# A change to a kernel

A Trainium2 kernel in raw Bass. Each change is traced through the code before it is run; then its result is given, and at the end why.

## The inputs

From the reference program:

~~~python
kernel_name = 'mk_flamingo_gated_d4_seqx_r4_73cd3e'
~~~

The reference program's inputs, by name, type and shape:

~~~text
x: float32 [16, 128, 256]
ctx_1024: float32 [16, 128, 256]
mask_BxSxS2_ik1: int32 [16, 128, 128]
g_xattn: float32 [4]
g_ffn: float32 [4]
L0_ffn_norm1_w: float32 [256]
L0_ffn_Wq: float32 [256, 256]
L0_ffn_Wk: float32 [256, 64]
L0_ffn_Wv: float32 [256, 64]
L0_ffn_Wo: float32 [256, 256]
L0_ffn_norm2_w: float32 [256]
L0_ffn_router_w: float32 [256, 8]
L0_ffn_router_b: float32 [8]
L0_ffn_W1: float32 [8, 256, 1024]
L0_ffn_b1: float32 [8, 1024]
L0_ffn_W2: float32 [8, 256, 1024]
L0_ffn_b2: float32 [8, 1024]
L0_ffn_W3: float32 [8, 1024, 256]
L0_ffn_b3: float32 [8, 256]
L1_xattn_Wq: float32 [256, 256]
L1_xattn_bq: float32 [256]
L1_xattn_Wk: float32 [256, 256]
L1_xattn_bk: float32 [256]
L1_xattn_Wv: float32 [256, 256]
L1_xattn_bv: float32 [256]
L1_xattn_Wo: float32 [256, 256]
L1_xattn_bo: float32 [256]
L1_ffn_sg_w: float32 [512, 256]
L1_ffn_su_w: float32 [512, 256]
L1_ffn_sd_w: float32 [256, 512]
L1_ffn_router_w: float32 [8, 256]
L1_ffn_routing_bias: float32 [8]
L1_ffn_wg: float32 [8, 512, 256]
L1_ffn_wu: float32 [8, 512, 256]
L1_ffn_wd: float32 [8, 256, 512]
L2_xattn_w_sim: float32 [768]
L2_xattn_b_sim: float32 [1]
L2_xattn_W_qv: float32 [1024, 256]
L2_xattn_b_qv: float32 [256]
L2_ffn_clip_x: float32 [1]
L2_ffn_clip_down: float32 [1]
L2_ffn_w_gate: float32 [704, 256]
L2_ffn_w_up: float32 [704, 256]
L2_ffn_w_down: float32 [256, 704]
L3_xattn_gamma: float32 [256]
L3_xattn_beta: float32 [256]
L3_ffn_Wg: float32 [4, 256]
L3_ffn_bg: float32 [4]
L3_ffn_Wi: float32 [1024, 256]
L3_ffn_Wo: float32 [256, 1024]
L3_ffn_A: float32 [4, 4, 256]
L3_ffn_B: float32 [4, 1024, 4]
~~~

## The kernel

This version passes the check below. Parts that the changes do not touch are left out, as marked.

~~~python
from contextlib import ExitStack
import numpy as np
import concourse.bass as bass
from concourse import mybir
ALU = mybir.AluOpType
ACT = mybir.ActivationFunctionType
AX = mybir.AxisListType.X
F32 = mybir.dt.float32
BF16 = mybir.dt.bfloat16
F32R = mybir.dt.float32r
I32 = mybir.dt.int32
U32 = mybir.dt.uint32
B, S, D = 16, 128, 256
P = 128
KD = D // P
T = B * S
NH, DH = 16, 16
NG = 4
LN_EPS = 1e-5
RMS_EPS = 1e-6
DECAY = 0.9
NEG_CAUSAL = -1e9
NEG_MASK = -9e15
BANK = 512
NB = 8
ROUND = 12582912.0
SLOTS = 256
WIDE, NARROW = 15, 9
ROUTED = WIDE + NARROW
CHUNKS = 2 * WIDE + NARROW
assert CHUNKS == (2 * T + 8 * (P - 1)) // P
TILE_KINDS = "BBSBBSBS" * 3
C_IDENT, C_DECAY, C_COS, C_SIN, C_CAUSAL, C_LESS, C_HEAD, C_IOTA, C_ROW, C_END = (
    0, 128, 256, 384, 512, 640, 768, 776, 792, 800)
def shape_constants():
    c = np.zeros((P, C_END), np.float32)
    t = np.arange(P)
    c[:, C_IDENT:C_IDENT + P] = np.eye(P)
    lag = t[None, :] - t[:, None]
    c[:, C_DECAY:C_DECAY + P] = np.where(lag >= 0, DECAY ** np.maximum(lag, 0).astype(np.float64), 0.0)
    half = D // 2
    power = 10000.0 ** (np.arange(half, dtype=np.float32) / np.float32(half)).astype(np.float64)
    theta = np.float32(1.0) / power.astype(np.float32)
    ang = t[:, None].astype(np.float32) * theta[None, :].astype(np.float32)
    c[:, C_COS:C_COS + half] = np.cos(ang.astype(np.float64))
# ... lines 46 to 52 stand in the diff
class Chain:
    def __init__(self, eng, sem):
        self.eng, self.sem, self.n = eng, sem, 0
    def step(self, ins):
        ins.then_inc(self.sem, 1)
        self.n += 1
    def wait(self):
        self.eng.wait_ge(self.sem, self.n)
def build(nc, I, out):
    top = ExitStack()
    names = {}
    layer_sems = []
    def sb_in(ctx, name, shape, dt=F32):
        return ctx.enter_context(nc.sbuf_tensor(name, shape, dt))
    def sem(name):
        names[name] = names.get(name, 0) + 1
        assert names[name] == 1, name
        handle = nc.alloc_semaphore(name=name)
        layer_sems.append(handle)
        return handle
    def end_layer():
        nc.clear_and_free_semaphores(list(layer_sems))
        nc.all_engine_barrier()
        layer_sems.clear()
    with top:
        X = sb_in(top, "X", [P, B, D])
        Z = sb_in(top, "Z", [P, B, D])
        CONST = sb_in(top, "CONST", [P, C_END])
        IDB = sb_in(top, "IDB", [P, P], BF16)
        GATES = sb_in(top, "GATES", [P, 8])
        STATS = sb_in(top, "STATS", [P, B, 6])
        MV = sb_in(top, "MV", [P, B, 2])
        RSTD = sb_in(top, "RSTD", [P, B])
        SMALL = sb_in(top, "SMALL", [P, 4, B])
        PS = top.enter_context(nc.psum_tensor("PS", [P, NB, BANK], F32))
        TOKENS = nc.dram_tensor("rows_by_token", (T, D), F32, kind="Internal").ap()
        YT = nc.dram_tensor("results_by_choice", (2 * T + CHUNKS * P, D), F32, kind="Internal").ap()
        ZT = None
        def new_zt(ctx):
            nonlocal ZT
            names["ZT"] = names.get("ZT", 0) + 1
            ZT = sb_in(ctx, f"ZT{names['ZT']}", [P, KD, T])
        IDENT = CONST[:, C_IDENT:C_IDENT + P]
        RND = sb_in(top, "RND", [P, 1])
        s_const = sem("const_loaded")
        s_ctx, s_ctxT = (nc.alloc_semaphore(name=n) for n in ("ctx_loaded", "ctxT_loaded"))
        context = ExitStack()
        CTX = sb_in(context, "CTX", [P, B, D])
        CTXT = sb_in(context, "CTXT", [P, KD, T])
        def stats(b, src):
            return nc.vector.bn_stats(STATS[:, b, :], src[:, b, :])
        def load():
            PARTS = 4
            s_x = [sem(f"x_loaded{n}") for n in range(PARTS)]
            s_xs, s_gate = sem("x_stats"), sem("gates_done")
            part = lambda n: slice(n * B // PARTS, (n + 1) * B // PARTS)
            with nc.Block() as block:
# ... lines 110 to 143 left out
        def layernorm(tag, rms=False, src=None, have_stats=False, turned=False, loads=()):
# ... lines 145 to 150 left out
            with nc.Block() as block:
# ... lines 152 to 216 left out
                def _(act):
# ... lines 218 to 220 left out
                    def normalise(h):
                        act.wait_ge(s_ok, h + 1)
                        for b in range(h * HB + 1, (h + 1) * HB, 2):
                            nc.scalar.activation(Z[:, b, :], src[:, b, :], ACT.Identity, bias=SMALL[:, 2, b:b + 1],
                                                 scale=RSTD[:, b:b + 1]).then_inc(s_za, 1)
# ... lines 226 to 329 left out
                        on_pool(pool)
        def cols_job(src, at, dst, c, n, bias=None):
            def empty(bank):
                target = dst[:, c, n * BANK:(n + 1) * BANK]
                if bias is None:
                    return nc.scalar.copy(target, bank)
                return nc.scalar.activation(target, bank, ACT.Identity, bias=bias[:, c:c + 1])
            return (src, at + c * P, P, None, "act", empty)
        def values_job(src, at, V, heads, n, r, bias=None):
            def empty(bank):
                target = V[:, n * (BANK // S) + r, :, 0:DH]
                rows = bank[:, 0:heads * DH].rearrange("p (h e) -> p h e", e=DH)
                if bias is None:
                    return nc.vector.tensor_copy(target, rows)
                return nc.vector.tensor_tensor(target, rows, bias.rearrange("p (h e) -> p h e", e=DH), ALU.add)
            return (src, at, heads * DH, r, "dve", empty)
        def decay_layer():
            with ExitStack() as c:
                SQ = sb_in(c, "l0x_SQ", [P, B, D])
                R = sb_in(c, "l0x_R", [P, B, D])
                s_sq, s_r, s_t, s_x, s_st = (sem(f"l0x_{n}") for n in ("sq", "r", "t", "x", "stats"))
                with nc.Block() as block:
                    @block.scalar
                    def _(act):
                        act.wait_ge(s_ctx, 16)
                        for j in range(B // 2):
                            nc.scalar.activation(SQ[:, 2 * j:2 * j + 2, :], CTX[:, 2 * j:2 * j + 2, :],
                                                 ACT.Square).then_inc(s_sq, 1)
                    @block.tensor
                    def _(pe):
                        for j in range(B // 2):
                            pe.wait_ge(s_sq, j + 1)
                            nc.tensor.matmul(PS[:, j, :], CONST[:, C_DECAY:C_DECAY + P], SQ[:, 2 * j:2 * j + 2, :],
                                             start=True, stop=True).then_inc(s_r, 1)
                    @block.vector
                    def _(dve):
                        def x_stats(j):
                            dve.wait_ge(s_x, j + 1)
                            for b in (2 * j, 2 * j + 1):
                                stats(b, X).then_inc(s_st, 1)
                        for j in range(B // 2):
                            two = slice(2 * j, 2 * j + 2)
                            dve.wait_ge(s_r, j + 1)
                            nc.vector.scalar_tensor_tensor(out=R[:, two, :],
                                                           in0=PS[:, j, :].rearrange("p (b d) -> p b d", b=2),
                                                           scalar=GATES[:, 0:1], in1=Z[:, two, :],
                                                           op0=ALU.mult, op1=ALU.mult).then_inc(s_t, 1)
                            if j >= 2:
                                x_stats(j - 2)
                        x_stats(B // 2 - 2)
                        x_stats(B // 2 - 1)
                    @block.gpsimd
                    def _(pool):
                        for j in range(B // 2):
                            two = slice(2 * j, 2 * j + 2)
                            pool.wait_ge(s_t, j + 1)
                            nc.gpsimd.tensor_tensor(X[:, two, :], X[:, two, :], R[:, two, :], ALU.add).then_inc(s_x, 1)
# ... lines 387 to 392 stand in the diff
                NM = sb_in(c, f"{tag}_NM", [P, ER, 8])
                RD = sb_in(c, f"{tag}_RD", [P, 2, NH])
                CM = sb_in(c, f"{tag}_CM", [P, 4, P], BF16)
                OS = sb_in(c, f"{tag}_OS", [P, BANK])
                names_ = ("cm", "kbd", "s", "max", "shifted", "exp", "turned", "pt", "pv", "rd", "ao", "clear", "os", "rows")
                (s_cm, s_kbd, s_s, s_max, s_shift, s_exp, s_turn, s_pt, s_pv, s_rd, s_ao, s_clear, s_os, s_row) = (
                    sem(f"{tag}_{n}") for n in names_)
                bank = lambda h, half: PS[:, 2 * (h % 2) + half, :]
                both = lambda h: PS[:, 2 * (h % 2):2 * (h % 2) + 2, :].rearrange("p u (g s) -> p (u g) s", s=P)
                TP = PS[:, 4:6, :].rearrange("p u n -> p (u n)")
                OT = PS[:, 6, :]
                O = PS[:, 7, :].rearrange("p (h e) -> p h e", e=32)
                STEPS = 2 * B
                with nc.Block() as block:
                    @block.gpsimd
                    def _(pool):
                        for h in range(STEPS):
                            b, chunk = h // 2, h % 2
                            if h >= KR:
                                pool.wait_ge(s_s, h - KR + 1)
                            nc.gpsimd.tensor_tensor(
                                KBD[:, h % KR, :, :],
                                KT[:, chunk, b * S:(b + 1) * S].rearrange("p (o s) -> p o s", o=1)
                                .broadcast_to([P, 4, S]),
                                CONST[:, C_HEAD:C_HEAD + 4].rearrange("p (h o) -> p h o", o=1)
                                .broadcast_to([P, 4, S]),
                                ALU.mult).then_inc(s_kbd, 1)
                    @block.tensor
                    def _(pe):
                        if causal:
                            pe.wait_ge(s_cm, 1)
                        def scores(h):
                            b, chunk = h // 2, h % 2
# ... lines 426 to 431 stand in the diff
                            for half in range(2):
                                rows = slice(64 * half, 64 * half + 64)
                                ins = nc.tensor.matmul(bank(h, half), QT[rows, chunk, b * S:(b + 1) * S],
# ... lines 435 to 441 stand in the diff
                                ins = nc.tensor.transpose(TP[:, n * P:(n + 1) * P],
                                                          E[:, h % ER, n * P:(n + 1) * P], IDENT)
                            ins.then_inc(s_turn, 1)
                        def values(h):
                            b, chunk = h // 2, h % 2
                            pe.wait_ge(s_pt, h + 1)
                            if h == 0:
                                pe.wait_ge(s_clear, 1)
                            if chunk == 0 and b >= 1:
                                pe.wait_ge(s_os, b)
                            for n in range(8):
                                head, slot, at = 8 * chunk + n, 2 * chunk + n // 4, 32 * (n % 4)
                                ins = nc.tensor.matmul(OT[at:at + DH + 1, slot * P:(slot + 1) * P],
                                                       V[:, b, head * groups // NH, :],
                                                       PT[:, h % PR, n * P:(n + 1) * P],
                                                       start=True, stop=True, skip_group_check=True)
                            ins.then_inc(s_pv, 1)
                        def turn_rows(b):
                            pe.wait_ge(s_os, b + 1)
                            if b >= 1:
                                pe.wait_ge(s_ao, b)
                            for slot in range(4):
                                ins = nc.tensor.transpose(PS[:, 7, slot * P:(slot + 1) * P],
                                                          OS[:, slot * P:(slot + 1) * P], IDENT)
                            ins.then_inc(s_row, 1)
                        for h in range(STEPS + 5):
                            if h < STEPS:
                                scores(h)
                            if h >= 6 and h % 2 == 0:
                                turn_rows((h - 6) // 2)
                            if 3 <= h < STEPS + 3:
                                turn(h - 3)
                            if 4 <= h < STEPS + 4:
                                values(h - 4)
                    @block.vector
                    def _(dve):
                        nc.vector.memset(OT, 0.0).then_inc(s_clear, 1)
                        if causal:
                            nc.vector.tensor_copy(
                                CM[:, :, :], CONST[:, C_CAUSAL:C_CAUSAL + P].rearrange("p (o s) -> p o s", o=1)
                                .broadcast_to([P, 4, P])).then_inc(s_cm, 1)
                        def largest(h):
                            dve.wait_ge(s_s, h + 1)
                            nc.vector.tensor_reduce(NM[:, h % ER, :], both(h), AX, ALU.max, negate=True).then_inc(s_max, 1)
                        def shift(h):
                            dve.wait_ge(s_max, h + 1)
# ... lines 488 to 495 stand in the diff
                            nc.vector.reciprocal(RD[:, b % 2, :], O[:, :, DH]).then_inc(s_rd, 1)
                        def norm(b):
                            dve.wait_ge(s_rd, b + 1)
                            nc.vector.tensor_tensor(
                                AO[:, b, :].rearrange("p (h e) -> p h e", e=DH), O[:, :, 0:DH],
                                RD[:, b % 2, :].rearrange("p (h o) -> p h o", o=1).broadcast_to([P, NH, DH]),
                                ALU.mult).then_inc(s_ao, 1)
                        for h in range(STEPS):
                            largest(h)
                            if h % 2 == 0 and h >= 6:
                                sums((h - 6) // 2)
                            shift(h)
                            if h % 2 == 0 and h >= 6:
                                norm((h - 6) // 2)
                        for b in range((STEPS - 8) // 2 + 1, B):
                            sums(b)
                            norm(b)
                    @block.scalar
                    def _(act):
                        def copy(h):
                            act.wait_ge(s_turn, h + 1)
                            if h >= PR:
                                act.wait_ge(s_pv, h - PR + 1)
                            nc.scalar.copy(PT[:, h % PR, :], TP).then_inc(s_pt, 1)
                        def columns(b):
                            act.wait_ge(s_pv, 2 * b + 2)
                            if b >= 1:
                                act.wait_ge(s_row, b)
                            nc.scalar.copy(OS[:, :], OT).then_inc(s_os, 1)
                        for h in range(STEPS + 4):
                            if 2 <= h < STEPS + 2:
                                copy(h - 2)
# ... lines 528 to 536 stand in the diff
                AO = sb_in(c, "l0a_AO", [P, B, D])
                with ExitStack() as c2:
                    V = sb_in(c2, "l0a_V", [P, B, NG, DH + 1])
                    QT = sb_in(c2, "l0a_QT", [P, KD, T])
                    KT = sb_in(c2, "l0a_KT", [P, KD, T])
                    with ExitStack() as c3:
                        W = sb_in(c3, "l0a_W", [P, KD, 2 * D + NG * DH])
                        XR = AO
                        with ExitStack() as c4:
                            ZS = sb_in(c4, "l0a_ZS", [P, B, 2, P])
                            TMP = sb_in(c4, "l0a_TMP", [P, 2, B, P])
                            N1 = sb_in(c4, "l0a_N1", [P, D])
                            CS = sb_in(c4, "l0a_CS", [P, 4, P])
                            RF = sb_in(c4, "l0a_RF", [P, 2, B])
                            s_w, s_n, s_st, s_var, s_sd, s_ok, s_cs, s_zs, s_za, s_p, s_xr, s_tr, s_td, s_ta = (
                                sem(f"l0a_{n}") for n in ("w", "norm_w", "steps", "var", "sd", "factors", "tables", "zs_dve",
                                                          "zs_act", "prod", "xr", "xr_turned", "zt_dve", "zt_act"))
                            with nc.Block() as block:
                                @block.sync
                                def _(sp):
                                    sp.dma_start(N1[:, :], I["norm1_rows"]).then_inc(s_n, 16)
                                    at = 0
                                    for w, n in (("L0_ffn_Wq", D), ("wk_rep", D), ("L0_ffn_Wv", NG * DH)):
                                        sp.dma_start(W[:, :, at:at + n],
                                                     I[w].rearrange("(k p) n -> p k n", p=P)).then_inc(s_w, 16)
                                        at += n
                                    sp.wait_ge(s_w, 48)
                                    sp.wait_ge(s_ctxT, 16)
                                HB = B // 2
                                half = lambda h: slice(h * HB, (h + 1) * HB)
                                apart = lambda b: X[:, b, :].rearrange("p (i two) -> p two i", two=2)
                                parity = lambda h, par: ZS[:, half(h), par, :]
                                table = lambda n: (CS[:, n, :].rearrange("p (o i) -> p o i", o=1)
                                                   .broadcast_to([P, HB, P]))
                                @block.vector
                                def _(dve):
                                    ch = Chain(dve, s_st)
                                    for b in range(B):
                                        ch.step(nc.vector.bn_aggr(MV[:, b, :], STATS[:, b, :]))
                                    ch.wait()
                                    nc.vector.tensor_scalar(SMALL[:, 0, :], MV[:, :, 1], LN_EPS, None, ALU.add).then_inc(s_var, 1)
                                    dve.wait_ge(s_n, 16)
                                    we = N1[:, :].rearrange("p (i two) -> p two i", two=2)
                                    for n, (tab, par) in enumerate(((C_COS, 0), (C_SIN, 1), (C_SIN, 0), (C_COS, 1))):
                                        nc.vector.tensor_tensor(CS[:, n, :], CONST[:, tab:tab + P], we[:, par, :],
                                                                ALU.mult).then_inc(s_cs, 1)
                                    dve.wait_ge(s_sd, 1)
                                    ch.step(nc.vector.reciprocal(RSTD[:, :], SMALL[:, 1, :]))
                                    ch.wait()
                                    ch.step(nc.vector.tensor_tensor(SMALL[:, 0, :], MV[:, :, 1], RSTD[:, :], ALU.mult))
                                    ch.wait()
                                    ch.step(nc.vector.tensor_tensor(SMALL[:, 0, :], SMALL[:, 0, :], RSTD[:, :], ALU.mult))
                                    ch.wait()
                                    nc.vector.tensor_scalar(SMALL[:, 0, :], SMALL[:, 0, :], RMS_EPS, None,
                                                            ALU.add).then_inc(s_var, 1)
                                    ch.step(nc.vector.scalar_tensor_tensor(out=SMALL[:, 2, :], in0=MV[:, :, 0], scalar=-1.0,
                                                                           in1=RSTD[:, :], op0=ALU.mult, op1=ALU.mult))
# ... lines 594 to 623 left out
                                def _(act):
# ... lines 625 to 628 left out
                                    for b in range(1, B, 2):
                                        nc.scalar.activation(ZS[:, b, :, :], apart(b), ACT.Identity, bias=RF[:, 1, b:b + 1],
                                                             scale=RF[:, 0, b:b + 1]).then_inc(s_za, 1)
# ... lines 632 to 645 left out
                        project("l0a_qkv", W[:, :, :], [ZT], lambda n: (
                            [cols_job(0, 0, QT, k, n) for k in range(KD)]
                            + [cols_job(0, D, KT, k, n) for k in range(KD)]
                            + [values_job(0, 2 * D, V, NG, n, r) for r in range(BANK // S)]), ones=V[:, :, :, DH],
# ... lines 650 to 697 left out
        def l1_tiles():
            for name, shape in (("V", [P, B, NH, DH + 1]), ("BC", [P, 2, KD]), ("WKV", [P, KD, 2 * D])):
# ... lines 700 to 713 left out
        class KeysValues:
# ... lines 715 to 737 left out
            def act(self, act, lo, hi):
                for u in range(lo, hi):
# ... lines 740 to 745 left out
                    else:
                        ins = nc.scalar.copy(l1["V"][:, n, :, 0:DH],
                                             self.bank(u)[:, 0:D].rearrange("p (h e) -> p h e", e=DH))
# ... lines 749 to 751 left out
        def l1_queries(QT, WO, BO):
            GR, GB = 4, 4
            with ExitStack() as c:
# ... lines 755 to 764 left out
                with nc.Block() as block:
# ... lines 766 to 815 left out
                    def _(act):
# ... lines 817 to 820 left out
                        def normalise(g):
                            act.wait_ge(s_ok, g + 1)
                            for b in range(GB * g, GB * (g + 1)):
                                nc.scalar.activation(Z[:, b, :], X[:, b, :], ACT.Identity, bias=SMALL[:, 2, b:b + 1],
                                                     scale=RSTD[:, b:b + 1]).then_inc(s_z, 1)
# ... lines 826 to 923 left out
        def top_two(s_chain_name, c, dve, SRC, M8, IX, IXF, OH, experts):
# ... lines 925 to 932 left out
            iota = CONST[:, C_IOTA:C_IOTA + experts].rearrange("p (o e) -> p o e", o=1).broadcast_to([P, B, experts])
            for k in range(2):
                c.step(nc.vector.tensor_tensor(
                    OH[:, k, :, :], iota,
                    IXF[:, :, k:k + 1].broadcast_to([P, B, experts]), ALU.is_equal))
            c.wait()
        def route(tag, RW, bias_rows, gating, gate, W12, ROWS, TAB, TE, weights, fill=None):
            E8 = 8
            with ExitStack() as c:
# ... lines 942 to 985 left out
                with nc.Block() as block:
# ... lines 987 to 1018 left out
                    def _(pool):
# ... lines 1020 to 1028 left out
                        for q in range(4):
                            pool.wait_ge(s_oa, q + 1)
                            nc.gpsimd.tensor_tensor(
                                OV[:, quarter(q), 1, :], OA[:, quarter(q), :],
                                CODE[:, quarter(q)].rearrange("p (n o) -> p n o", o=1).broadcast_to([P, QN, CH]),
                                ALU.mult).then_inc(s_oc, 1)
                    @block.scalar
                    def _(act):
# ... lines 1037 to 1039 left out
                        if gating == "softmax":
                            nc.scalar.activation(G[:, 0, :], G[:, 0, :], ACT.Exp).then_inc(s_a, 1)
                        else:
                            nc.scalar.activation(L[:, :, :], L[:, :, :], ACT.Exp, scale=-1.0).then_inc(s_a, 1)
# ... lines 1044 to 1052 left out
                    def _(dve):
                        c = Chain(dve, s_dve)
                        dve.wait_ge(s_log, 1)
                        ins = nc.vector.tensor_tensor(
                            L[:, :, :], logits,
                            bias_rows.rearrange("p (o e) -> p o e", o=1).broadcast_to([P, B, E8]), ALU.add)
# ... lines 1059 to 1118 left out
                        expert_row = lambda t, n: t.rearrange("p (o e) -> p o e", o=1).broadcast_to([P, n, t.shape[1]])
                        tile_col = lambda t, n: t.rearrange("p (t o) -> p t o", o=1).broadcast_to([P, t.shape[1], n])
# ... lines 1121 to 1137 left out
                        over_e = lambda t: t.rearrange("p (o e) -> p o e", o=1).broadcast_to([P, B, E8])
# ... lines 1139 to 1179 left out
                        row = lambda t, n: t.rearrange("p (o n) -> p o n", o=1).broadcast_to([P, QN, n])
                        col = lambda t, n: t.rearrange("p (n o) -> p n o", o=1).broadcast_to([P, QN, n])
# ... lines 1182 to 1186 left out
                        if weights.bias:
                            c.step(nc.vector.tensor_tensor(
                                weights.PICK[:, :, :],
                                CONST[:, C_ROW:C_ROW + 8].rearrange("p (o f) -> p o f", o=1).broadcast_to([P, NARROW, 8]),
# ... lines 1191 to 1244 left out
        def expert_tiles(tag, weights, TAB, fill=None, place=None):
# ... lines 1246 to 1248 left out
            RING = 4
# ... lines 1250 to 1270 left out
            with ExitStack() as c:
                UH = sb_in(c, f"{tag}_UH", [P, RING, KD, 2, P], F32R)
                UL = sb_in(c, f"{tag}_UL", [P, RING, KD, 2, P], F32R)
                DH = sb_in(c, f"{tag}_DH", [P, RING, D], F32R)
                DL = sb_in(c, f"{tag}_DL", [P, RING, D], F32R)
# ... lines 1276 to 1291 left out
                (s_uh, s_ul, s_dh, s_dl, s_turn, s_ch, s_cl, s_up_done, s_silu, s_hr, s_ht, s_hh, s_hl, s_y,
# ... lines 1293 to 1302 left out
                with nc.Block(no_gpsimd_drain=True) as block:
# ... lines 1304 to 1327 left out
                    def _(pe):
                        def turn(t):
# ... lines 1330 to 1336 left out
                            ins.then_inc(s_turn, 1)
                        def up(t, f):
# ... lines 1339 to 1357 left out
                            else:
# ... lines 1359 to 1364 left out
                                if bias:
                                    s = small_index(t)
                                    ins = nc.tensor.matmul(half, PICK[:, s, f:f + 1].broadcast_to([P, P]), BROW[:, :],
# ... lines 1368 to 1374 left out
                        def down(t, f):
# ... lines 1376 to 1382 left out
                            for r in range(R(t)):
                                for p, (h, w) in enumerate(((HH, DH), (HH, DL), (HL, DH))):
# ... lines 1385 to 1405 left out
                    def _(act):
# ... lines 1407 to 1415 left out
                        def down_high(n):
                            t, f = divmod(n, NF)
                            if 0 <= t < tiles:
# ... lines 1419 to 1422 left out
                                nc.scalar.copy(DH[:, f % RING, :], DN[:, t % 2, f, :]).then_inc(s_dh, 1)
# ... lines 1424 to 1446 left out
                        def cols_high(t):
                            act.wait_ge(s_turn, t + 1)
# ... lines 1449 to 1474 left out
                    def _(dve):
# ... lines 1476 to 1515 left out
                        def out_rows(t):
# ... lines 1517 to 1520 left out
                            nc.vector.tensor_tensor(
                                Y[:, t % 2, 0:R(t), :], yb(t),
                                BD[:, t % 2, :].rearrange("p (o d) -> p o d", o=1).broadcast_to([P, R(t), D]),
# ... lines 1524 to 1541 left out
                    def _(pool):
                        def gather(t):
                            if t >= 2:
                                pool.wait_ge(s_turn, t - 1)
# ... lines 1546 to 1562 left out
                        for t in range(tiles):
                            for f in range(NF):
                                pool.wait_ge(s_dh, count(t, f) + 1)
                                nc.gpsimd.tensor_tensor(DL[:, f % RING, :], DN[:, t % 2, f, :],
                                                        DH[:, f % RING, :].bitcast(F32), ALU.subtract).then_inc(s_dl, 1)
# ... lines 1568 to 1574 left out
        class Combine:
            RING = 8
# ... lines 1577 to 1605 left out
        def l0_moe():
# ... lines 1607 to 1612 left out
            with ExitStack() as c1:
# ... lines 1614 to 1616 left out
                with ExitStack() as c2:
# ... lines 1618 to 1626 left out
                    with nc.Block() as block:
# ... lines 1628 to 1641 left out
                        def _(pool):
                            nc.gpsimd.memset(l1["V"][:, :, :, DH], 1.0).then_inc(s_one, 1)
# ... lines 1644 to 1699 left out
        class SharedExpert:
            def __init__(self, c, tag, FF, gate):
                self.FF, self.gate = FF, gate
                self.UH, self.UL = (sb_in(c, f"{tag}_U{n}", [P, KD, 2, FF], F32R) for n in "HL")
                self.DH, self.DL = (sb_in(c, f"{tag}_D{n}", [P, FF // P, D], F32R) for n in "HL")
            def run(self, tag, lo, hi, split=None, on_sp=None, combine=None):
                UH, UL, DH, DL = self.UH, self.UL, self.DH, self.DL
# ... lines 1707 to 1709 left out
                with ExitStack() as c:
# ... lines 1711 to 1724 left out
                    with nc.Block() as block:
# ... lines 1726 to 1730 left out
                        def _(pe):
                            def down(n):
                                for r in range(R):
# ... lines 1734 to 1742 left out
                                    passes = [(h, w, f) for f in range(NF) for h, w in ((HH, DH), (HH, DL), (HL, DH))]
# ... lines 1744 to 1766 left out
                        def _(act):
# ... lines 1768 to 1778 left out
                            if split:
                                for k in range(KD):
                                    nc.scalar.copy(UH[:, k, :, :], split[0][:, k, :, :]).then_inc(s_wh, 1)
                                nc.scalar.copy(DH[:, :, :], split[1][:, :, :]).then_inc(s_wh, 1)
# ... lines 1783 to 1793 left out
                        def _(dve):
# ... lines 1795 to 1810 left out
                            if split:
# ... lines 1812 to 1816 left out
                                nc.vector.tensor_tensor(DL[:, :, :], split[1][:, :, :], DH[:, :, :].bitcast(F32),
# ... lines 1818 to 1846 left out
        def rows_softmax(tag, QT, extra_col, E, NMAX, mask=None, scale=1.0):
            with ExitStack() as c:
                RS = sb_in(c, f"{tag}_RS", [P, 2, B])
                LG = sb_in(c, f"{tag}_LG", [P, 4, S]) if mask else None
                s_s, s_max, s_exp, s_u, s_rec, s_e, s_m = (
                    sem(f"{tag}_{n}") for n in ("scores", "max", "exp", "extra", "recip", "softmax", "masked"))
                W = S + (1 if extra_col else 0)
                with nc.Block() as block:
                    @block.tensor
                    def _(pe):
                        for b in range(B):
                            if b >= 4:
                                pe.wait_ge(s_exp, b - 3)
# ... lines 1860 to 1869 left out
                    def _(dve):
                        for b in range(B):
# ... lines 1872 to 1875 left out
                            if mask:
                                if b >= 4:
                                    dve.wait_ge(s_exp, b - 3)
                                nc.vector.scalar_tensor_tensor(out=LG[:, b % 4, :], in0=logits, scalar=scale,
# ... lines 1880 to 1885 left out
                            nc.vector.tensor_reduce(NMAX[:, b:b + 1], logits, AX, ALU.max,
                                                    negate=True).then_inc(s_max, 1)
                        dve.wait_ge(s_exp, B)
                        nc.vector.reciprocal(RS[:, 1, :], RS[:, 0, :]).then_inc(s_rec, 1)
                        dve.wait_ge(s_rec, 1)
                        nc.vector.tensor_tensor(
                            E[:, :, :], E[:, :, :],
                            RS[:, 1, :].rearrange("p (b o) -> p b o", o=1).broadcast_to([P, B, S]),
                            ALU.mult).then_inc(s_e, 1)
                    @block.scalar
                    def _(act):
                        for b in range(B):
                            act.wait_ge(s_max, b + 1)
                            src = LG[:, b % 4, :] if mask else PS[:, b % 4, 0:S]
                            nc.scalar.activation(E[:, b, :], src, ACT.Exp, bias=NMAX[:, b:b + 1],
                                                 accum_out=RS[:, 0, b:b + 1]).then_inc(s_exp, 1)
        def turn_squares(tag, E, ET):
            s_tr, s_ev = sem(f"{tag}_turned"), sem(f"{tag}_copied")
            with nc.Block() as block:
                @block.tensor
                def _(pe):
                    for b in range(B):
                        ins = nc.tensor.transpose(PS[:, b // 4, (b % 4) * S:(b % 4 + 1) * S], E[:, b, :], IDENT)
# ... lines 1909 to 1948 left out
        def l2_attention():
# ... lines 1950 to 1953 left out
            with ExitStack() as c:
# ... lines 1955 to 1959 left out
                E = sb_in(c, "l2a_E", [P, B, S])
# ... lines 1961 to 1964 left out
                NM = sb_in(c, "l2a_NM", [P, B])
# ... lines 1966 to 1975 left out
                (s_bq, s_st, s_var, s_sd, s_ok, s_zd, s_za, s_g, s_gc, s_tr, s_zt, s_zw, s_s, s_max, s_exp, s_rec,
# ... lines 1977 to 1989 left out
                with nc.Block() as block:
# ... lines 1991 to 1998 left out
                    def _(pe):
# ... lines 2000 to 2013 left out
                        def scores(b):
                            pe.wait_ge(s_zw, 2 * b + 2)
                            if b >= 1:
                                pe.wait_ge(s_exp, b)
# ... lines 2018 to 2021 left out
                        def turn_e(b):
# ... lines 2023 to 2025 left out
                            nc.tensor.transpose(ebank, E[:, b, :], IDENT).then_inc(s_etr, 1)
# ... lines 2027 to 2156 left out
                    def _(act):
# ... lines 2158 to 2160 left out
                        def normalise(b):
                            act.wait_ge(s_ok, 1 if b < HEAD else 2)
                            nc.scalar.activation(Z[:, b, :], X[:, b, :], ACT.Identity, bias=SMALL[:, 2, b:b + 1],
                                                 scale=RSTD[:, b:b + 1]).then_inc(s_za, 1)
                        def weighted(b):
                            act.wait_ge(s_zt, b + 1)
                            for k in range(KD):
                                nc.scalar.activation(ZW[:, k, tok(b)], ZT[:, k, tok(b)], ACT.Identity,
                                                     bias=WC[:, 1, k:k + 1], scale=WC[:, 2, k:k + 1]).then_inc(s_zw, 1)
                        def exponential(b):
                            act.wait_ge(s_max, b + 1)
                            nc.scalar.activation(E[:, b, :], sbank, ACT.Exp, bias=NM[:, b:b + 1],
                                                 accum_out=RS[:, 0, b:b + 1]).then_inc(s_exp, 1)
                        def scale(b):
                            act.wait_ge(s_rec, b + 1)
                            nc.scalar.mul(E[:, b, :], E[:, b, :], RS[:, 1, b:b + 1]).then_inc(s_sc, 1)
# ... lines 2177 to 2182 left out
                        def batt(g):
# ... lines 2184 to 2186 left out
                            nc.scalar.activation(BT[:, g % 2, :], small[0:GROUP, 0:S], ACT.Exp, bias=BR[:, g, 0:1],
# ... lines 2188 to 2206 left out
                        def next_normalise(n, lo, hi):
                            act.wait_ge(f2["s_ok"], n + 1)
                            act.wait_ge(s_bar, hi // GROUP)
                            for b in range(lo, hi):
                                nc.scalar.activation(Z[:, b, :], X[:, b, :], ACT.Identity, bias=SMALL[:, 2, b:b + 1],
                                                     scale=RSTD[:, b:b + 1]).then_inc(f2["s_z_act"], 1)
# ... lines 2213 to 2219 left out
                        for t in range(STEPS):
# ... lines 2221 to 2224 left out
                            if 2 <= t < B + 2:
                                scale(t - 2)
# ... lines 2227 to 2236 left out
                            if t == 4:
                                act.wait_ge(f2["s_loaded"], 48)
                                nc.scalar.activation(f2["CL"][:, :], f2["CL"][:, :], ACT.Exp,
                                                     scale=-1.0).then_inc(f2["s_clip_exp"], 1)
# ... lines 2241 to 2253 left out
                    def _(dve):
# ... lines 2255 to 2261 left out
                        def largest(b):
                            dve.wait_ge(s_s, b + 1)
                            nc.vector.tensor_reduce(NM[:, b:b + 1], sbank, AX, ALU.max, negate=True).then_inc(s_max, 1)
                        def recip(b):
                            dve.wait_ge(s_exp, b + 1)
# ... lines 2267 to 2270 left out
                        def best(g):
                            dve.wait_ge(s_max, GROUP * (g + 1))
                            dve.wait_ge(s_ld, 64)
                            nc.vector.tensor_scalar(MF[:, GROUP * g:GROUP * (g + 1)], NM[:, GROUP * g:GROUP * (g + 1)],
# ... lines 2275 to 2303 left out
                        def prepare(t):
# ... lines 2305 to 2341 left out
                            if t == 16:
                                nc.vector.tensor_tensor(
                                    f2["DG"][:, :, :],
                                    CONST[:, C_IDENT:C_IDENT + P].rearrange("p (o d) -> p o d", o=1).broadcast_to([P, KD, P]),
                                    WS[:, 0, NW2:].rearrange("p (k o) -> p k o", o=1).broadcast_to([P, KD, P]),
# ... lines 2347 to 2426 left out
        def l2_ffn():
            CL, SX, FS, SD, UPT, DNT = (f2[n] for n in ("CL", "SX", "FS", "SD", "UPT", "DNT"))
            NBLK, BT = T // BANK, BANK // P
            with ExitStack() as c:
# ... lines 2431 to 2457 left out
                with nc.Block() as block:
# ... lines 2459 to 2497 left out
                    def _(act):
                        def round_z(n):
                            if n >= 2:
                                act.wait_ge(s_zw, n - 1)
                            nc.scalar.activation(TZ[:, n % 2, :], zrows(n), ACT.Identity, scale=SX[:, 1:2],
# ... lines 2503 to 2510 left out
                        def silu(u):
# ... lines 2512 to 2515 left out
                            nc.scalar.activation(SG[0:m, u % 2, :], gate(u), ACT.Silu, scale=FS[0:m, ch:ch + 1]).then_inc(s_s, 1)
# ... lines 2517 to 2534 left out
                        for n in range(NBLK):
                            for q in range(4):
                                part = piece(H, n, q)
                                nc.scalar.activation(part, part, ACT.Identity, scale=SH[0:part.shape[0], 1:2],
# ... lines 2539 to 2620 left out
        def l3_attention():
            HEAD, PARTS = 4, 4
            PB = B // PARTS
            with ExitStack() as c:
# ... lines 2625 to 2627 left out
                E = sb_in(c, "l3a_E", [P, B, S])
                ET = sb_in(c, "l3a_ET", [P, B, S])
                NM = sb_in(c, "l3a_NM", [P, 2, B])
# ... lines 2631 to 2637 left out
                (s_gl, s_st, s_var, s_sd, s_ok, s_zd, s_za, s_ng, s_gb, s_tr, s_ztd, s_zta, s_s, s_max, s_sh, s_exp, s_rec,
# ... lines 2639 to 2645 left out
                def both(eng, b, even, odd):
                    eng.wait_ge(odd if b % 2 else even, b // 2 + 1)
                with nc.Block() as block:
# ... lines 2649 to 2655 left out
                    def _(pe):
                        def turn(b):
                            both(pe, b, s_zd, s_za)
                            if b >= 2:
                                both(pe, b - 2, s_ztd, s_zta)
# ... lines 2661 to 2663 left out
                        def scores(b):
                            pe.wait_ge(s_ng, b // PB + 1)
                            both(pe, b, s_ztd, s_zta)
                            if b >= 2:
                                pe.wait_ge(s_exp, b - 1)
# ... lines 2669 to 2673 left out
                        def turn_e(b):
                            pe.wait_ge(s_exp, b + 1)
                            if b >= 2:
                                pe.wait_ge(s_et, b - 1)
                            nc.tensor.transpose(ebank(b), E[:, b, :], IDENT).then_inc(s_etr, 1)
# ... lines 2679 to 2693 left out
                    def _(act):
# ... lines 2695 to 2697 left out
                        def normalise(b):
                            act.wait_ge(s_ok, 1 if b < HEAD else 2)
                            nc.scalar.activation(Z[:, b, :], X[:, b, :], ACT.Identity, bias=SMALL[:, 2, b:b + 1],
                                                 scale=RSTD[:, b:b + 1]).then_inc(s_za, 1)
# ... lines 2702 to 2704 left out
                        def exponential(b):
                            act.wait_ge(s_sh, b + 1)
                            nc.scalar.activation(E[:, b, :], sbank(b), ACT.Exp, bias=NM[:, 1, b:b + 1], scale=D ** -0.5,
                                                 accum_out=RS[:, 0, b:b + 1]).then_inc(s_exp, 1)
# ... lines 2709 to 2726 left out
                        for b in range(B):
                            nc.scalar.activation(Z[:, b, :], Y[:, b, :], ACT.Identity, bias=SMALL[:, 2, b:b + 1],
                                                 scale=RSTD[:, b:b + 1]).then_inc(s_hat, 1)
                    @block.gpsimd
                    def _(pool):
                        pool.wait_ge(s_gb, 1)
                        for b in range(B):
                            both(pool, b, s_zd, s_za)
# ... lines 2735 to 2740 left out
                    def _(dve):
# ... lines 2742 to 2753 left out
                        def largest(b):
                            dve.wait_ge(s_s, b + 1)
                            nc.vector.tensor_reduce(NM[:, 0, b:b + 1], sbank(b), AX, ALU.max, negate=True).then_inc(s_max, 1)
                            dve.wait_ge(s_max, b + 1)
                            nc.vector.tensor_scalar(NM[:, 1, b:b + 1], NM[:, 0, b:b + 1], D ** -0.5, None,
                                                    ALU.mult).then_inc(s_sh, 1)
                        def recip(b):
                            dve.wait_ge(s_exp, b + 1)
# ... lines 2762 to 2803 left out
        def l3_ffn():
# ... lines 2805 to 2808 left out
            RING, HELD = 6, 4
            RS = 2 * 32 + E4 * RK
            NG3 = E4 + E4 * RK
            with ExitStack() as c:
# ... lines 2813 to 2862 left out
                with nc.Block() as block:
# ... lines 2864 to 2975 left out
                    def _(act):
# ... lines 2977 to 2979 left out
                        def normalise(b):
                            act.wait_ge(s_ok, 1 if b < FIRST else 2)
                            nc.scalar.activation(Z[:, b, :], X[:, b, :], ACT.Identity, bias=SMALL[:, 2, b:b + 1],
                                                 scale=RSTD[:, b:b + 1]).then_inc(s_za, 1)
# ... lines 2984 to 2986 left out
                        def exponential(g):
                            act.wait_ge(s_lg, g + 1)
                            nc.scalar.activation(LG[:, group[g], :], LG[:, group[g], :], ACT.Exp).then_inc(s_ex, 1)
# ... lines 2990 to 3049 left out
                    def _(pool):
                        def diagonal(n):
# ... lines 3052 to 3054 left out
                            nc.gpsimd.tensor_tensor(
                                DG[:, n % 2, :, :],
                                IDENT.rearrange("p (o s) -> p o s", o=1).broadcast_to([P, R, P]),
                                RT[:, 1, n * R:(n + 1) * R].rearrange("p (b o) -> p b o", o=1).broadcast_to([P, R, P]),
# ... lines 3059 to 3077 left out
                    def _(dve):
                        ch = Chain(dve, s_st)
                        col = lambda v, n: v.rearrange("p (b o) -> p b o", o=1).broadcast_to([P, v.shape[1], n])
# ... lines 3081 to 3086 left out
                        def shifted(g):
                            v = group[g]
                            dve.wait_ge(s_l, 1 if g == 0 else 4)
                            ch.step(nc.vector.tensor_tensor(
                                LG[:, v, :], low[g][:, :, 0:E4],
                                BG[:, :].rearrange("p (o e) -> p o e", o=1).broadcast_to([P, v.stop - v.start, E4]), ALU.add))
# ... lines 3093 to 3114 left out
                        def choose(g):
# ... lines 3116 to 3120 left out
                            iota = CONST[:, C_IOTA:C_IOTA + E4].rearrange("p (o e) -> p o e", o=1).broadcast_to([P, nb, E4])
                            for k in range(2):
                                ch.step(nc.vector.tensor_tensor(
                                    OH[:, k, v, :], iota, IXF[:, v, k:k + 1].broadcast_to([P, nb, E4]), ALU.is_equal))
                            ch.wait()
                            for k in range(2):
                                ch.step(nc.vector.tensor_tensor(
                                    LW[:, k, v, :].rearrange("p b (e r) -> p b e r", e=E4),
                                    low[g][:, :, E4:].rearrange("p b (e r) -> p b e r", e=E4),
                                    OH[:, k, v, :].rearrange("p b (e o) -> p b e o", o=1).broadcast_to([P, nb, E4, RK]),
# ... lines 3131 to 3226 left out
def kernel(**inputs):
# ... lines 3228 to 3232 left out
    rows = lambda v: _np.ascontiguousarray(_np.broadcast_to(v.reshape(1, -1), (P, v.size)))
    cols = lambda v: v.reshape(-1, P).T
    arrays = {
# ... lines 3236 to 3243 left out
        "wk_rep": _np.repeat(a["L0_ffn_Wk"].reshape(D, NG, 1, DH), NH // NG, axis=2).reshape(D, D),
# ... lines 3245 to 3265 left out
    arrays["l0_b3_rows"] = _np.broadcast_to(a["L0_ffn_b3"][:, None, :], (8, P, D))
# ... lines 3267 to 3303 left out
~~~

## The check

Each version is built for the chip and then run in the instruction-level simulator with its race detector on. The run must end, and the outputs must be finite and agree with the reference within bounds. A version can fail by a data race, a semaphore race, a deadlock, NaN or inf, wrong values, a read of memory that it has not written, or a refusal by the build. The simulator fills memory that was never written with NaN and refuses most reads of bytes that still belong to an earlier tile.

## Change 1, to the kernel above

~~~diff
--- before.py
+++ after.py
@@ -46,7 +46,7 @@
     c[:, C_SIN:C_SIN + half] = np.sin(ang.astype(np.float64))
     c[:, C_CAUSAL:C_CAUSAL + P] = np.where(t[None, :] > t[:, None], NEG_CAUSAL, 0.0)
     c[:, C_LESS:C_LESS + P] = t[:, None] < t[None, :]
-    c[:, C_HEAD:C_HEAD + 4] = (t[:, None] % 64) // DH == np.arange(4)[None, :]
+    c[:, C_HEAD:C_HEAD + 4] = ((t[:, None] % 64) // DH == np.arange(4)[None, :]) * DH ** -0.5
     c[:, C_IOTA:C_IOTA + 16] = np.arange(16)[None, :]
     c[:, C_ROW:C_ROW + 8] = (t[:, None] % 64 - np.arange(8)[None, :]) / 8.0
     return c
@@ -387,6 +387,7 @@
         def attention_core(tag, QT, KT, V, AO, groups, causal):
             with ExitStack() as c:
                 ER, PR, KR = 4, 2, 3
+                SHIFTED = 7
                 KBD = sb_in(c, f"{tag}_KBD", [P, KR, 4, P])
                 E = sb_in(c, f"{tag}_E", [P, ER, 2 * BANK])
                 PT = sb_in(c, f"{tag}_PT", [P, PR, 2 * BANK])
@@ -426,6 +427,7 @@
                             pe.wait_ge(s_kbd, h + 1)
                             if h >= 2:
                                 pe.wait_ge(s_shift, h - 1)
+                                pe.wait_ge(s_exp, 2 * (h - 2) + 1)
                             if causal:
                                 for half in range(2):
                                     nc.tensor.matmul(bank(h, half), IDB[:, :], CM[:, :, :], start=True, stop=False)
@@ -435,7 +437,7 @@
                                                        KBD[rows, h % KR, :, :], start=not causal, stop=True)
                             ins.then_inc(s_s, 1)
                         def turn(h):
-                            pe.wait_ge(s_exp, h + 1)
+                            pe.wait_ge(s_exp, 2 * (h + 1))
                             if h >= 1:
                                 pe.wait_ge(s_pt, h)
                             for n in range(8):
@@ -488,8 +490,8 @@
                             if h >= ER:
                                 dve.wait_ge(s_turn, h - ER + 1)
                             nc.vector.tensor_tensor(
-                                E[:, h % ER, :].rearrange("p (g s) -> p g s", s=P), both(h),
-                                NM[:, h % ER, :].rearrange("p (g o) -> p g o", o=1).broadcast_to([P, 8, P]),
+                                E[:, h % ER, 0:SHIFTED * P].rearrange("p (g s) -> p g s", s=P), both(h)[:, 0:SHIFTED, :],
+                                NM[:, h % ER, 0:SHIFTED].rearrange("p (g o) -> p g o", o=1).broadcast_to([P, SHIFTED, P]),
                                 ALU.add).then_inc(s_shift, 1)
                         def sums(b):
                             dve.wait_ge(s_row, b + 1)
@@ -528,9 +530,14 @@
                             if h >= 4 and h % 2 == 0:
                                 columns((h - 4) // 2)
                             if h < STEPS:
+                                act.wait_ge(s_max, h + 1)
+                                if h >= ER:
+                                    act.wait_ge(s_turn, h - ER + 1)
+                                nc.scalar.activation(E[:, h % ER, SHIFTED * P:8 * P], both(h)[:, SHIFTED, :], ACT.Exp,
+                                                     bias=NM[:, h % ER, SHIFTED:8]).then_inc(s_exp, 1)
                                 act.wait_ge(s_shift, h + 1)
-                                nc.scalar.activation(E[:, h % ER, :], E[:, h % ER, :], ACT.Exp,
-                                                     scale=DH ** -0.5).then_inc(s_exp, 1)
+                                nc.scalar.activation(E[:, h % ER, 0:SHIFTED * P], E[:, h % ER, 0:SHIFTED * P],
+                                                     ACT.Exp).then_inc(s_exp, 1)
         def l0_attention():
             with ExitStack() as c:
                 new_zt(c)
~~~

### Trace

1. The hunks, in order.
   - `shape_constants`: the four `C_HEAD` columns become 0 or `DH ** -0.5` = 0.25 instead of 0 or 1.
   - `attention_core`: new Python name `SHIFTED = 7`.
   - PE `scores(h)`: extra wait `pe.wait_ge(s_exp, 2 * (h - 2) + 1)` for h >= 2.
   - PE `turn(h)`: threshold on `s_exp` goes from h+1 to 2(h+1).
   - DVE `shift(h)`: covers groups 0..6 of `both(h)`, columns 0..895 of `E[:, h % 4, :]`.
   - ACT loop: a narrow Exp from PSUM group 7 into E columns 896..1023 with bias from `NM`, then a wide Exp in place over columns 0..895 without the scale. Each increments `s_exp`.

2. Values. KBD is `KT * C_HEAD`, so the score matmul now gives 0.25·q·k. 0.25 is a power of two, so the scaling is exact in fp32. `largest` stores the negated maximum of the scaled scores, the narrow Exp computes exp(s + NM), and the wide one exp of the already shifted value. Both equal the former exp(0.25·(s - max)). In the causal case the mask CM is not scaled by 0.25 any more: a masked score sits near -1e9 instead of an effective -2.5e8, and both exponentials are 0. The only printed reader of `C_HEAD` is the KBD product. The values close.

3. Shapes and legality. `both(h)` is [128, 8, 128]; `both(h)[:, 7, :]` is [128, 128]. The output `E[:, h % ER, 896:1024]` is [128, 128]. The bias `NM[:, h % ER, 7:8]` is [128, 1], in SBUF, fp32. ScalarE may read PSUM and takes a per-partition bias. DVE's `E[..., 0:896]` rearranges to 7 groups of 128, against `NM[..., 0:7]` broadcast to [128, 7, 128]. It still has one PSUM input. All legal.

4. Does `s_exp` count correctly? ACT issues narrow(h), then wide(h), so narrow(h) makes it 2h+1 and wide(h) makes it 2h+2. Only ACT increments it, and ScalarE's queue is strict FIFO by the Trainium skill's PSUM page.
   - h = 2: `scores(2)` waits for 1, narrow(0).
   - h = 17: waits for 31, narrow(15), whose value is 2·15+1 = 31.
   - h = 31: waits for 59, narrow(29).
   - `turn(0)` waits for 2, `turn(31)` for 64, and 32 steps end at 64.

   The thresholds match the increments.

5. Can the new PE wait close a cycle? Take PE trip 10. `scores(10)` needs shift(8) and narrow(8). ACT trip 8 first runs copy(6), which needs turn(6), issued in PE trip 9. Then columns(2) needs s_pv >= 6, from values(5) in PE trip 9, and s_row >= 2, from turn_rows(1) in PE trip 8. Narrow(8) then needs s_max >= 9 and s_turn >= 5. DVE's shift(8) follows sums(1), which needs turn_rows(1) from PE trip 8. Everything belongs to PE trips before 10.
   At the start, `scores(2)` needs narrow(0), which needs only largest(0). At the end, `scores(31)` needs narrow(29), behind copy(27) from turn(27) in PE trip 30. Of the tail waits, turn(31) at trip 34 and values(31) at trip 35 depend on ACT trip 31 and ACT trip 33 respectively. ACT trip 31 needs copy(29), from PE trip 32. No cycle.

6. Reuse of E and NM. Narrow(4) writes E slot 0, columns 896..1023, which turn(0) read; `act.wait_ge(s_turn, h - ER + 1)` is 1 there, so turn(0) is complete. Wide(h) waits `s_shift >= h+1` for the DVE write of the columns it rewrites.
   For NM, could largest(4) overwrite slot 0 while narrow(0) reads its bias? largest(4) waits s_s >= 5, `scores(4)` waited s_exp >= 5, which is narrow(2), after narrow(0). The chain closes it.

7. Reuse of score banks. `bank(h, half)` is bank 2·(h%2)+half. Scores(2) rewrites banks 0 and 1 after s_shift >= 1 and s_exp >= 1, so both readers of step 0 have finished. PE writes against reads are ordered.

8. The remaining pair is ACT's PSUM read against DVE's PSUM read. Group g of `both(h)` lies in half g // 4: groups 0..3 in the first bank, 4..7 in the second. `SHIFTED` = 7 therefore cuts inside the second bank. For h = 0:
   - DVE shift(0) reads groups 0..3 of bank 0 and groups 4..6 of bank 1, columns 0..383.
   - ACT narrow(0) reads bank 1, columns 384..511, on the same 128 partitions.

   Is there a wait between them? DVE `shift(h)` opens with `dve.wait_ge(s_max, h + 1)`; the narrow Exp is behind `act.wait_ge(s_max, h + 1)`. Both are released by the same increment. `act.wait_ge(s_shift, h + 1)` stands after the narrow Exp, and DVE waits for no `s_exp`. Nothing orders the two.

9. Do two reads at different columns matter? The Trainium skill's PSUM page states that ScalarE and VectorE accessing one bank and quadrant at once raise `PSUM_COLLISION`, reads against reads included and disjoint columns of the bank included, and that colliding readers mostly get wrong data. So the suspicion does not close on the columns being disjoint or on neither party writing. Different quadrants would excuse it, but both use all 128 partitions.
   In the old code ACT never touched banks 0..3 here: its Exp worked on E in SBUF, and its PSUM reads were TP in banks 4 and 5 and OT in bank 6.

10. How close in time are they? At h = 0 and h = 1 ACT has no copy pending and DVE has nothing between largest and shift, so both start on the `s_max` increment. DVE reads bank 0 first if it streams in order, so its bank 1 part starts 512 elements later, and the 128-element narrow read may be over by then. Actual cycle overlap at h = 0 is therefore not certain.
    At h = 7, ACT comes from copy(5), so its start relative to shift(7) shifts and can land on groups 4..6. At even h >= 6 DVE may wait in `sums` between the two, which separates them by luck only. The lack of an order holds on every one of the 32 steps; overlap in the same cycle depends on the schedule.

11. Weighing. Counts, values, slot reuse, shapes and the deadlock check close. The one fault is ACT's new read of group 7 in the second score bank, unordered with DVE's shift read of groups 4..6 of that bank. It is present from h = 0 of the first use of `attention_core`. The doubt left is whether the detector treats two reads of one bank as a conflict; if it ignores them, the version would pass. The forecast is a PSUM bank conflict between ACT and DVE.

Verdict before the run: it fails with a data race (chance of passing: 36 in 100).

### Result

The version failed with a data race.

~~~text
PsumBankConflict: PSUM bank conflict (core 0): Activation READ(PS) and the earlier DVE READ(PS) both use PSUM bank 1, partitions 0-31, and nothing orders them: the earlier instruction is DVE instruction #142 and engine Activation is only synchronized with DVE instructions through #141.
Prior Instruction I-1671 : DVE TensorTensor wait:S[l0a_max]>=1 out=[dt.float32@l0a_E_set:[[4096, 128], [1, 896]]] in=[dt.float32@PS_set:[[4096, 128], [1, 896]], dt.float32@l0a_NM_set:[[32, 128], [1, 7], [0, 128]]] op=AluOpType.add  update:S[l0a_shifted]++1
Current Instruction I-1891 : ACT Activation wait:S[l0a_max]>=1 out=[dt.float32@l0a_E_set+896:[[4096, 128], [1, 128]]] in=[dt.float32@PS_set+896:[[4096, 128], [1, 128]], dt.float32@l0a_NM_set+7:[[32, 128], [1, 1]], 1, 0] func=ActivationFunctionType.Exp  update:S[l0a_exp]++1
~~~

## Trying a fix

Step 8 found this fault: the Activation read at `PS_set+896` and DVE instruction #142, whose read runs to column 895, share PSUM bank 1 behind the same wait `l0a_max` >= 1. A repair that leaves both reads as they are must order them; raising the narrow Exp's wait to `s_shift` keeps both reads and every count.

~~~diff
--- before.py
+++ after.py
@@ -531,10 +531,9 @@
                                 columns((h - 4) // 2)
                             if h < STEPS:
-                                act.wait_ge(s_max, h + 1)
+                                act.wait_ge(s_shift, h + 1)
                                 if h >= ER:
                                     act.wait_ge(s_turn, h - ER + 1)
                                 nc.scalar.activation(E[:, h % ER, SHIFTED * P:8 * P], both(h)[:, SHIFTED, :], ACT.Exp,
                                                      bias=NM[:, h % ER, SHIFTED:8]).then_inc(s_exp, 1)
-                                act.wait_ge(s_shift, h + 1)
                                 nc.scalar.activation(E[:, h % ER, 0:SHIFTED * P], E[:, h % ER, 0:SHIFTED * P],
                                                      ACT.Exp).then_inc(s_exp, 1)
~~~

`shift(h)` itself waits for `s_max` >= h+1, so the new wait also covers the bias and puts the narrow read after DVE's last read of that bank pair. `largest(h + 2)` follows `scores(h + 2)`, which waited for narrow(h), so the next reuse is ordered too. The new risk is a cycle, but `shift(h)` needs nothing beyond PE trip h, while narrow(h) is first needed in trip h+2. Left-out readers of `C_HEAD` remain a small doubt. Chance of passing: 91 in 100.

The patched version passed the check.

The run confirms the added order in the check, and that it closes no cycle; the patched version was not run on a chip. It cures the fault, since each narrow Exp now follows the completed `shift(h)`. It gives up the overlap of each narrow Exp with `shift(h)`, and with the `sums` that precedes it at even h >= 6; ScalarE still takes group 7 straight from PSUM. The kept `s_turn` wait is redundant, because `shift(h)` already waits for the same count.

## Why change 1 failed

The deciding rule is in the Trainium skill's PSUM page: two different engines must not access one bank and quadrant at once, reads against reads and disjoint columns included. Before the change only VectorE read the score banks, in `largest(h)` and `shift(h)`, and ScalarE's Exp worked in SBUF.

A chip could report the collision and return wrong values: the page gives mostly wrong data for colliding readers. Whether the two reads overlap in time on a chip was not tested.

The trace in hindsight. Step 8 decided it, and step 9 applied the right rule. The result settles the doubt in step 11: the checker does treat two unordered reads of one bank by two engines as a conflict.

Step 7 is false in "both readers of step 0": three instructions read those banks, `largest(0)`, `shift(0)` and narrow(0). Its conclusion stands, since `shift(0)` waits for `largest(0)` through `s_max`.

Step 5 is incomplete for `turn(31)`: it also waits for `s_pt` >= 31, which is copy(30) in ACT trip 32. That copy needs turn(30) from PE trip 33, so there is still no cycle.

The counts in step 4 hold: 31 at h = 17, 59 at h = 31 and 64 for `turn(31)`; so does 5 for `scores(4)` in step 6. The patched version leaves the values and increments as they were, and its pass supports steps 2 and 4. Step 10's timing remains a guess about the chip. The run showed no second fault.

To carry over. When part of a PSUM read moves from VectorE to ScalarE, work out which banks and quadrants each part covers: if both engines read one bank in the same 32-partition quadrant, as when the cut falls inside a bank, one engine's read must be ordered after the other's completion, even though neither writes to PSUM and the columns are disjoint.
